# A change to a kernel

A Trainium2 kernel in raw Bass. Each change is traced through the code before it is run; then its result is given, and at the end why.

## The kernel

This version passes the check below. Parts that the changes do not touch are left out, as marked.

~~~python
from contextlib import ExitStack
import numpy as np
import concourse.bass as bass
from concourse import mybir
F32 = mybir.dt.float32
F32R = mybir.dt.float32r
BF16 = mybir.dt.bfloat16
I32 = mybir.dt.int32
ALU = mybir.AluOpType
ACT = mybir.ActivationFunctionType
P = 128
BATCH = 4
SEQ = 1024
HALF = 512
CH = SEQ // P
CPH = HALF // P
HID = 512
KT = HID // P
NSTATE = 16
DPG = P // NSTATE
NGRP = P // DPG
TAPS = 4
TOPK = SEQ // 2
GAMMA = 0.96875
EPS = 1e-5
TINY = 2.0 ** -126
UNITS = 2 * BATCH
COLS = {}
_at = 0
for _name, _n in [("w1_s", KT), ("w2_s", KT), ("h1_s", KT), ("h2_s", KT), ("w3_s", 1), ("theta", 1),
                  ("b_in", 2), ("conv_w", TAPS), ("conv_b", 1), ("D", 1), ("b_out", 1), ("b1", KT),
                  ("b2", 1), ("b_x", 2), ("A_log", NGRP), ("gamma_col", 1)]:
    COLS[_name] = slice(_at, _at + _n)
    _at += _n
NCOLS = _at
PERIODS = range(-1, UNITS + 1)
LEAD = NGRP // 2
NPLAIN = 3
NSTATES = 8
QUAD = 4
NBEATS = CH
NYNT = 2
def group_of(k):
    return k % QUAD * (NGRP // QUAD) + k // QUAD
def units(p):
    def within(t, first=0):
        return t if first <= t < UNITS else None
    return within(p - 2), within(p - 1), within(p), within(p + 1), within(p + 2, 1)
def scanned(p, s):
    u = p if s >= LEAD else p - 1
    return (u, (s - LEAD) % NGRP) if 0 <= u < UNITS else (None, None)
def after(p, s):
    return (p, s + 1) if s < NGRP - 1 else (p + 1, 0)
def slots(p):
    return range(NGRP if p < UNITS else LEAD + 3)
def chunk_at(u, pos):
    own = u % 2 * CPH
    return own + pos if pos < CPH else (own + pos) % CH
def compare_slots(u):
    return (-5, -4, -3, -2) + ((0, 0, 0, 0) if u == UNITS - 1 else (10, 10, 10, 10))
def rank_slots(u):
    return (1, 1, 1, 1, 1, 1, 1, 1) if u == UNITS - 1 else (5, 5, 7, 7, 12, 12, 12, 12)
def weights_slot(u):
    return 1 if u == UNITS - 1 else 12
def down_slots(u):
    return {UNITS - 1: (2, 2), UNITS - 2: (13, 13)}.get(u, (13, 14))
def update_slot(u):
    return {UNITS - 1: 3, UNITS - 2: 14}.get(u, 15)
L0_ACT = [("xnT", 0), ("q", 0)]
L0_DVE = [("scores", 0), ("outer", 0)]
L1_ACT = []
L1_DVE = []
# ... lines 73 to 96 left out
HIDDEN = [(k, t, m) for t in range(UNITS) for k in ("z", "h1", "h2") for m in range(KT)]
def done(order, job):
    return order.index(job) + 1
def program(nc, x_tok, x_feat, small, w_in0, h_w, w3T, retention_w, l1_w, w2_l1, conv_rows, decay_mask, gamma_row,
            identity, before_mask, spread, gather, out):
    with ExitStack() as ctx:
        def sb(name, shape, dt=F32):
            return ctx.enter_context(nc.sbuf_tensor(name, shape, dt))
        def ps(name, shape, dt=F32):
            return ctx.enter_context(nc.psum_tensor(name, shape, dt))
        def sem(name):
            return ctx.enter_context(nc.semaphore(name))
# ... lines 109 to 128 left out
        gat = sb("gat", [P, 2 * P // QUAD - DPG])
# ... lines 130 to 134 left out
        decay = sb("decay", [P, NGRP])
# ... lines 136 to 138 left out
        W_IN, W_B, W_C, W_R, W_OUT, W_1 = (lw[:, 0:2 * P], lw[:, 2 * P:3 * P], lw[:, 3 * P:4 * P],
                                           lw[:, 4 * P:5 * P], lw[:, 5 * P:6 * P], lw[:, 6 * P:])
        xt = sb("xt", [P, CH, P])
        xg = xt
        xr = sb("xr", [P, 2, SEQ])
# ... lines 144 to 164 left out
        A, B = (hidAh, hidAl), (hidBh, hidBl)
# ... lines 166 to 183 left out
        yg = Bt
        Ct = sb("Ct", [P, SEQ])
        gate = sb("gate", [P, SEQ])
        g1 = sb("g1", [P, SEQ])
        hs = sb("hs", [P, NSTATES, HALF])
        carry = sb("carry", [P, NGRP])
# ... lines 190 to 192 left out
        bank1a = ps("bank1a", [P, HALF])
        bank1d = ps("bank1d", [P, HALF])
        xbank = [ps(f"xbank{i}", [P, HALF]) for i in range(2)]
        ybank = ps("ybank", [P, HALF])
        x_tok_in = [sem(f"x_tok_in{i}") for i in range(2)]
        x_feat_in = [sem(f"x_feat_in{i}") for i in range(4)]
        stored = [sem(f"stored{i}") for i in range(4)]
# ... lines 200 to 242 left out
        l1_act_done = sem("l1_act_done")
        l1_dve_full = sem("l1_dve_full")
        l1_dve_done = sem("l1_dve_done")
# ... lines 246 to 257 left out
        ranked = sem("ranked")
        mod_ready = sem("mod_ready")
        g1_ready = sem("g1_ready")
        xs_full = sem("xs_full")
        xb_ready = sem("xb_ready")
        xs_done = sem("xs_done")
        carried = sem("carried")
        p_ready = sem("p_ready")
        y_full = sem("y_full")
        d_ready = sem("d_ready")
        yg_ready = sem("yg_ready")
        o_ready = sem("o_ready")
        NPARAM = 6
        NPARAM_L1 = 6
        hs_ = lambda t: slice(t % 2 * HALF, (t % 2 + 1) * HALF)
        ck = lambda c: slice(c * P, (c + 1) * P)
        chunks = lambda t: range(t % 2 * CPH, (t % 2 + 1) * CPH)
        cs_ = lambda t: slice(t % 2 * CPH, (t % 2 + 1) * CPH)
        x_of = lambda t: xr[:, t // 2 % 2, hs_(t)]
        step = lambda u, k: u * NGRP + k
        def scale(name, m=0):
            s = COLS[name].start + m
            return col[:, s:s + 1]
        raw_h = [fh[:].rearrange("p k t -> p (k t)"), hs[:, 0:KT].rearrange("p a t -> p (a t)")]
        raw_w12, raw_w3 = Bt[:], Ct[:, 0:KT * P]
        raw_spr = g1[:, 0:NGRP // 2 * P]
        raw_conv = gate[:, 0:TAPS * P].rearrange("p (k d) -> p k d", k=TAPS)
        FFN_WEIGHTS = [(raw_w12, w12h[:].rearrange("p a n -> p (a n)"), w12l[:].rearrange("p a n -> p (a n)"))]
        for i in range(2):
            FFN_WEIGHTS.append((raw_h[i], hTh[:, i].rearrange("p k n -> p (k n)"),
                                hTl[:, i].rearrange("p k n -> p (k n)")))
        FFN_WEIGHTS.append((raw_w3, w3h[:].rearrange("p k n -> p (k n)"), w3l[:].rearrange("p k n -> p (k n)")))
        block = ctx.enter_context(nc.Block())
        @block.sync
        def _(sp):
            def load_tok(t):
                if t >= 2:
                    sp.wait_ge(l0_dve_full, done(L0_DVE, ("outer", t - 2)))
                sp.dma_start(xt[:, cs_(t)], x_tok[t // 2][:, cs_(t)]).then_inc(x_tok_in[t % 2], 16)
            def load_feat(t):
                if t >= 4:
                    sp.wait_ge(stored[t % 4], t // 4 * 16)
                sp.dma_start(x_of(t), x_feat[t // 2][:, hs_(t)]).then_inc(x_feat_in[t % 4], 16)
            def store(t):
                sp.wait_ge(o_ready, t + 1)
                sp.dma_start(out[t // 2][:, hs_(t)], x_of(t)).then_inc(stored[t % 4], 16)
            load_tok(0)
            load_tok(1)
            sp.dma_start(ident[:], identity).then_inc(params, 16)
            sp.dma_start(col[:], small).then_inc(params, 16)
            sp.dma_start(w_qk, retention_w[:, 0:2]).then_inc(params, 16)
            sp.dma_start(w_v[:], retention_w[:, 2]).then_inc(params, 16)
            sp.dma_start(raw_w12, w_in0).then_inc(raw_loaded[0], 16)
            for i in range(2):
                sp.dma_start(raw_h[i], h_w[:, i]).then_inc(raw_loaded[1 + i], 16)
            sp.dma_start(raw_w3, w3T).then_inc(raw_loaded[3], 16)
            for t in range(4):
                load_feat(t)
            for t in range(2, 6):
                load_tok(t)
            store(0)
            load_feat(4)
            load_tok(6)
            store(1)
            load_feat(5)
            load_tok(7)
            store(2)
            load_feat(6)
            store(3)
            load_feat(7)
            for t in range(4, UNITS):
                store(t)
            for i in range(4):
                sp.wait_ge(stored[i], UNITS // 4 * 16)
        @block.gpsimd
        def _(pool):
            pool.memset(half_neg[:], -0.5).then_inc(consts_set, 1)
            pool.memset(mem[:, 0, :], 0.0).then_inc(consts_set, 1)
            pool.memset(ones[:], 1.0).then_inc(consts_set, 1)
            pool.memset(earlier[:, 0:HALF - P], 0.0).then_inc(earlier_ready, 1)
            pool.memset(earlier[:, HALF:], TINY).then_inc(earlier_ready, 1)
            def rstd_l0(t):
                c = cs_(t)
                pool.wait_ge(eps0, t + 1)
                pool.tensor_tensor(rstd0[:, c], ve0[:, c], half_neg[:, c], ALU.pow).then_inc(rstd0_ready, 1)
                pool.wait_ge(rstd0_ready, t + 1)
                pool.wait_ge(negmean0_ready, t + 1)
                pool.tensor_tensor(shift0[:, c], negmean0[:, c], rstd0[:, c], ALU.mult).then_inc(shift0_ready, 1)
            def rstd_l1(t):
                c = cs_(t)
                pool.wait_ge(eps1, t + 1)
                pool.tensor_tensor(rstd1[:, c], ve1[:, c], half_neg[:, c], ALU.pow).then_inc(rstd1_ready, 1)
                pool.wait_ge(rstd1_ready, t + 1)
                pool.wait_ge(negmean1_ready, t + 1)
                pool.tensor_tensor(shift1[:, c], negmean1[:, c], rstd1[:, c], ALU.mult).then_inc(shift1_ready, 1)
            def low_xn(t):
                pool.wait_ge(l0_act_done, done(L0_ACT, ("xnT", t)))
                pool.tensor_tensor(xnTl[:], xnT[:], xnTh[:, hs_(t)].bitcast(F32),
                                   ALU.subtract).then_inc(xn_low, 1)
            def scale_q(t):
                pool.wait_ge(l0_dve_full, done(L0_DVE, ("scores", t)))
                v = lambda a: a[:, hs_(t)].rearrange("p (c i) -> p c i", i=P)
                pool.tensor_tensor(v(qg), v(q), grow[:].rearrange("p (o i) -> p o i", o=1).broadcast_to([P, CPH, P]),
                                   ALU.mult).then_inc(qg_ready, 1)
            def low_hidden(kind, t, m):
                k = HIDDEN.index((kind, t, m))
                if kind == "z":
                    pool.wait_ge(z_high, t * KT + m + 1)
                else:
                    pool.wait_ge(l0_act_done, done(L0_ACT, (kind, t, m)))
                high, low = pair[kind, t % 2]
                pool.tensor_tensor(low[:, m, :], plain[:, k % NPLAIN, :], high[:, m, :].bitcast(F32),
                                   ALU.subtract).then_inc(hidden_low, 1)
            def add_residual(t):
                pool.wait_ge(l0_dve_done, done(L0_DVE, ("s", t)))
                pool.wait_ge(x_feat_in[t % 4], (t // 4 + 1) * 16)
                pool.tensor_tensor(x_of(t), x_of(t), g0[:, hs_(t)], ALU.add).then_inc(x1_ready, 1)
            def add_tokens(t):
                pool.wait_ge(l1_dve_done, done(L1_DVE, ("ffn", t)))
                pool.tensor_tensor(g1[:, hs_(t)], g1[:, hs_(t)], ynT[:, t % NYNT, :], ALU.add).then_inc(mod_ready, 1)
            def add_output(t):
                pool.wait_ge(l1_dve_done, done(L1_DVE, ("out", t)))
                pool.tensor_tensor(x_of(t), g1[:, hs_(t)], x_of(t), ALU.add).then_inc(o_ready, 1)
            def weigh_states(u, k):
                i = step(u, k)
                h = hs[:, i % NSTATES, :]
                if k == 0:
                    pool.wait_ge(l1_act_done, done(L1_ACT, ("C", u)))
                pool.wait_ge(xs_done, i + 1)
                if u % 2 == 0:
                    pool.tensor_copy(carry[:, k:k + 1], h[:, HALF - 1:HALF]).then_inc(carried, 1)
                    pool.wait_ge(carried, u // 2 * NGRP + k + 1)
                pool.tensor_tensor(h, h, Ct[:, hs_(u)], ALU.mult).then_inc(p_ready, 1)
            def slot(p, s):
                e, t, n, v, w = units(p)
                u, k = scanned(p, s)
                if n is not None and s == 0:
                    add_residual(n)
                if v is not None:
                    if 1 <= s < 1 + KT:
                        low_hidden("z", v, s - 1)
                    elif 6 <= s < 6 + KT:
                        low_hidden("h1", v, s - 6)
                if w is not None and s == 11:
                    low_xn(w)
                if v is not None and 11 <= s < 11 + KT:
                    low_hidden("h2", v, s - 11)
                if n is not None and s == 2:
                    rstd_l1(n)
                if w is not None and s == 8:
                    rstd_l0(w)
                if u is not None:
                    weigh_states(u, k)
                if v is not None and v > 0 and s == 5:
                    scale_q(v)
                if s == 4 and e is not None and e != UNITS - 2:
                    add_output(e)
                if t is not None and s == update_slot(t):
                    add_tokens(t)
                if t is not None and t >= UNITS - 2 and s == (9 if t == UNITS - 1 else 15):
                    add_output(t)
            pool.wait_ge(consts_set, 3)
            rstd_l0(0)
            for i in (1, 2):
                raw, high, low = FFN_WEIGHTS[i]
                pool.wait_ge(weight_high, i + 1)
                pool.tensor_tensor(low, raw, high.bitcast(F32), ALU.subtract).then_inc(weight_low_h, 1)
            low_xn(0)
            scale_q(0)
            pool.wait_ge(l1_params, 16 * NPARAM_L1)
            pool.tensor_scalar(earlier[:, HALF - P:HALF], tri, TINY, None, ALU.mult).then_inc(earlier_ready, 1)
            pool.tensor_tensor(w_conv[:], lw[:, 0:P].rearrange("p (o d) -> p o d", o=1).broadcast_to([P, TAPS, P]),
                               raw_conv, ALU.mult).then_inc(w_conv_ready, 1)
            for p in PERIODS:
                for s in slots(p):
                    slot(p, s)
        @block.scalar
        def _(act):
            act.dma_start(mask[:], decay_mask).then_inc(params, 16)
# ... lines 437 to 440 left out
            act.wait_ge(params, 16 * NPARAM)
            act.activation(theta1[:], col[:, COLS["theta"]], ACT.Exp, scale=0.0).then_inc(theta_ready, 1)
            act.activation(aexp[:], col[:, COLS["A_log"]], ACT.Exp).then_inc(aexp_ready, 1)
            act.wait_ge(aexp_ready, 1)
            act.activation(decay[:], aexp[:], ACT.Exp, scale=-1.0).then_inc(decay_ready, 1)
            def high_weights(i):
                raw, high, _ = FFN_WEIGHTS[i]
                act.wait_ge(raw_loaded[i], 16)
                act.activation(high, raw, ACT.Copy).then_inc(weight_high, 1)
            def full0(job):
                act.wait_ge(l0_act_full, done(L0_ACT, job))
                return bank0a[L0_ACT.index(job) % 2]
            def take1(job, out_ap, func=ACT.Copy, **kw):
                act.wait_ge(l1_act_full, done(L1_ACT, job))
                act.activation(out_ap, bank1a[:], func, **kw).then_inc(l1_act_done, 1)
            def plain_free(k):
                if k >= NPLAIN:
                    act.wait_ge(hidden_low, k - NPLAIN + 1)
            def hidden(kind, t, m):
                k = HIDDEN.index((kind, t, m))
                plain_free(k)
                bank = full0((kind, t, m))
                act.activation(plain[:, k % NPLAIN, :], bank[:], ACT.Gelu, scale=scale(kind + "_s", m))
                act.activation(pair[kind, t % 2][0][:, m, :], bank[:], ACT.Gelu,
                               scale=scale(kind + "_s", m)).then_inc(l0_act_done, 1)
            def z_silu(t, m):
                k = HIDDEN.index(("z", t, m))
                plain_free(k)
                bank = full0(("z1", t, m))
                act.activation(plain[:, k % NPLAIN, :], bank[:], ACT.Silu, scale=scale("w1_s", m)).then_inc(l0_act_done, 1)
            def z_round(t, m):
                k = HIDDEN.index(("z", t, m))
                if m % 2 == 0:
                    act.wait_ge(z2_done, t * 2 + m // 2 + 1)
                else:
                    act.wait_ge(l0_dve_done, done(L0_DVE, ("z2", t, m)))
                act.activation(pair["z", t % 2][0][:, m, :], plain[:, k % NPLAIN, :], ACT.Copy).then_inc(z_high, 1)
            def gate_l0(t):
                bank = full0(("w3", t))
                act.activation(g0[:, hs_(t)], bank[:], ACT.Silu, scale=scale("w3_s")).then_inc(l0_act_done, 1)
            def retention_in(t):
                bank = full0(("xnT", t))
                act.activation(xnT[:], bank[:], ACT.Copy)
                act.activation(xnTh[:, hs_(t)], bank[:], ACT.Copy).then_inc(l0_act_done, 1)
            def retention_q(t):
                bank = full0(("q", t))
                act.activation(q[:, hs_(t)], bank[:], ACT.Copy).then_inc(l0_act_done, 1)
            def take_u(t):
                bank = full0(("u", t))
                act.activation(u_sum[:, hs_(t)], bank[:], ACT.Copy).then_inc(l0_act_done, 1)
            def to_tokens(t):
                bank = full0(("tok", t))
                act.activation(yn[:].rearrange("p c d -> p (c d)"), bank[:], ACT.Copy).then_inc(l0_act_done, 1)
            def norm_l0(t):
                act.wait_ge(shift0_ready, t + 1)
                for c in chunks(t):
                    last = act.activation(xn[:, c, :], xt[:, c, :], ACT.Identity, bias=shift0[:, c:c + 1],
                                          scale=rstd0[:, c:c + 1])
                last.then_inc(xn_ready, 1)
                act.wait_ge(xn_ready, t + 1)
                act.activation(xg[:, cs_(t)], xn[:, cs_(t)], ACT.Copy, scale=scale("gamma_col")).then_inc(xg_ready, 1)
            def norm_l1(t):
                act.wait_ge(shift1_ready, t + 1)
                for j, c in enumerate(chunks(t)):
                    last = act.activation(yn[:, j, :], yn[:, j, :], ACT.Identity, bias=shift1[:, c:c + 1],
                                          scale=rstd1[:, c:c + 1])
                last.then_inc(yn_ready, 1)
            def take_scores(t):
                if t >= 2:
                    act.wait_ge(beats_ready, (t - 1) * CH)
                take1(("score", t), srow[:, hs_(t)])
            def score_columns(t):
                act.wait_ge(l1_act_full, done(L1_ACT, ("score_col", t)))
                act.activation(scol[:, t // 2 % 2, cs_(t)], bank1a[:].rearrange("p (c i) -> p c i", i=P)[:, :, 0],
                               ACT.Copy).then_inc(l1_act_done, 1)
            def sigmoid_half(b):
                act.wait_ge(l1_act_done, done(L1_ACT, ("score", 2 * b + 1)))
                if b > 0:
                    act.wait_ge(o_ready, 2 * b)
                act.activation(g1[:], srow[:], ACT.Tanh, scale=0.5).then_inc(tanh_ready, 1)
                act.wait_ge(tanh_ready, b + 1)
                act.activation(g1[:], g1[:], ACT.Copy, bias=0.5, scale=0.5).then_inc(sig_ready, 1)
            def take_gate(t):
                take1(("gate", t), gate[:, hs_(t)], ACT.Silu, bias=scale("b_in", 1))
            def convolved(t):
                if t == 0:
                    act.wait_ge(b_conv_step, 5)
                    act.wait_ge(w_conv_ready, 1)
                if t >= 2:
                    act.wait_ge(yg_ready, t - 1)
                take1(("conv", t), xc[:, hs_(t)], ACT.Silu, bias=b_conv[:, 0:1])
                act.wait_ge(l1_act_done, done(L1_ACT, ("conv", t)))
                for half in range(2):
                    rows = slice(half * P // 2, (half + 1) * P // 2)
                    last = act.activation(xpair[rows, half, hs_(t)], xc[rows, hs_(t)], ACT.Copy)
                last.then_inc(x_high, 1)
            def take_B(t):
                if t >= 2:
                    act.wait_ge(l1_dve_full, done(L1_DVE, ("out", t - 2)))
                take1(("B", t), Bt[:, hs_(t)], ACT.Identity, bias=scale("b_x", 0))
            def take_C(t):
                if t >= 2:
                    act.wait_ge(p_ready, step(t - 1, 0))
                take1(("C", t), Ct[:, hs_(t)], ACT.Identity, bias=scale("b_x", 1))
            def mod_up(t, m):
                bank = full0(("ffn", t, m))
                act.activation(fh[:, m, :], bank[:], ACT.Gelu_apprx_tanh, bias=scale("b1", m)).then_inc(l0_act_done, 1)
            def mod_gate(t):
                act.wait_ge(mod_ready, t + 1)
                act.activation(g1[:, hs_(t)], g1[:, hs_(t)], ACT.Silu).then_inc(g1_ready, 1)
            def slot(p, s):
                e, t, n, v, w = units(p)
# ... lines 553 to 624 left out
        def _(pe):
            def open0a(job):
                i = L0_ACT.index(job)
                if i >= 2:
                    pe.wait_ge(l0_act_done, i - 1)
                return bank0a[i % 2]
            def open0d(job):
                i = L0_DVE.index(job)
                if i >= 1:
                    pe.wait_ge(l0_dve_done, i)
                return bank0d
            def open1a(job):
                i = L1_ACT.index(job)
                if i >= 1:
                    pe.wait_ge(l1_act_done, i)
                return bank1a
            def open1d(job):
                i = L1_DVE.index(job)
                if i >= 1:
                    pe.wait_ge(l1_dve_done, i)
                return bank1d
            def retention_in(t):
                pe.wait_ge(xn_ready, t + 1)
                bank = open0a(("xnT", t))
                for j, c in enumerate(chunks(t)):
                    last = pe.transpose(bank[:, ck(j)], xn[:, c, :], ident[:])
                last.then_inc(l0_act_full, 1)
            def retention_q(t):
                bank = open0a(("q", t))
                pe.wait_ge(l0_act_done, done(L0_ACT, ("xnT", t)))
                pe.matmul(bank[:], qk[:], xnT[:], start=True, stop=True).then_inc(l0_act_full, 1)
            def scores(t):
                bank = open0d(("scores", t))
                pe.wait_ge(l0_act_done, done(L0_ACT, ("q", t)))
                for j, c in enumerate(chunks(t)):
                    last = pe.matmul(bank[:, ck(j)], xnT[:, ck(j)], q[:, ck(c)], start=True, stop=True)
                last.then_inc(l0_dve_full, 1)
            def outer(t):
                pe.wait_ge(xg_ready, t + 1)
                bank = open0d(("outer", t))
                for j, c in enumerate(chunks(t)):
                    last = pe.matmul(bank[:, ck(j)], xg[:, c, :], xn[:, c, :], start=True, stop=True)
                last.then_inc(l0_dve_full, 1)
            def retention_out(t):
                bank = open0a(("u", t))
                pe.wait_ge(qg_ready, t + 1)
                pe.wait_ge(l0_dve_done, done(L0_DVE, ("outer", t)))
                for j, c in enumerate(chunks(t)):
                    pe.matmul(bank[:, ck(j)], xn[:, c, :], sc[:, c, :], start=True, stop=False)
                    last = pe.matmul(bank[:, ck(j)], mem[:, c, :], qg[:, ck(c)], start=False, stop=True)
                last.then_inc(l0_act_full, 1)
            def value(t):
                bank = open0d(("s", t))
                pe.wait_ge(l0_act_done, done(L0_ACT, ("u", t)))
                pe.matmul(bank[:], w_v[:], u_sum[:, hs_(t)], start=True, stop=True).then_inc(l0_dve_full, 1)
            def rest(exact):
                def split_product(bank, terms, start=True, stop=True):
                    passes = []
                    for wh, wl, xh, xl in terms:
                        passes += [(wh, xh), (wh, xl)] if exact else [(wh, xh), (wh, xl), (wl, xh)]
                    for n, (w, x) in enumerate(passes):
                        last = pe.matmul(bank[:], w, x, start=(start and n == 0), stop=(stop and n == len(passes) - 1))
                    return last
                def z1(t, m):
                    pe.wait_ge(xn_low, t + 1)
                    bank = open0a(("z1", t, m))
                    split_product(bank, [(w12h[:, 0, ck(m)], w12l[:, 0, ck(m)], xnTh[:, hs_(t)],
                                          xnTl[:])]).then_inc(l0_act_full, 1)
                def z2(t, m):
                    pe.wait_ge(xn_low, t + 1)
                    if m % 2 == 0:
                        if m > 0:
                            pe.wait_ge(z2_done, t * 2 + m // 2)
                        elif t > 1:
                            pe.wait_ge(l1_act_done, done(L1_ACT, ("score_col", t - 2)))
                        bank = bank1a
                    else:
                        bank = open0d(("z2", t, m))
                    split_product(bank, [(w12h[:, 1, ck(m)], w12l[:, 1, ck(m)], xnTh[:, hs_(t)],
                                          xnTl[:])]).then_inc(z2_full if m % 2 == 0 else l0_dve_full, 1)
                def split_ready(kind, t, m):
                    pe.wait_ge(hidden_low, HIDDEN.index((kind, t, m)) + 1)
# ... lines 707 to 717 left out
                def ffn_out(t):
                    bank = open0a(("w3", t))
                    high, low = pair["h2", t % 2]
                    for kt in range(KT):
                        split_ready("h2", t, kt)
                        last = split_product(bank, [(w3h[:, kt, :], w3l[:, kt, :], high[:, kt, :], low[:, kt, :])],
                                             kt == 0, kt == KT - 1)
                    last.then_inc(l0_act_full, 1)
                def to_tokens(t):
                    bank = open0a(("tok", t))
                    pe.wait_ge(x1_ready, t + 1)
                    for j in range(CPH):
                        last = pe.transpose(bank[:, ck(j)], x_of(t)[:, ck(j)], ident[:])
                    last.then_inc(l0_act_full, 1)
                def norm_to_features(t):
                    bank = open1a(("xnT", t))
                    pe.wait_ge(z2_done, min(t + 2, UNITS) * 2)
                    pe.wait_ge(yn_ready, t + 1)
                    for j in range(CPH):
                        last = pe.transpose(bank[:, ck(j)], yn[:, j, :], ident[:])
                    last.then_inc(l1_act_full, 1)
                def project(job, t, w):
                    bank = open1a((job, t))
                    pe.wait_ge(l1_act_done, done(L1_ACT, ("xnT", t)))
                    pe.matmul(bank[:], w, ynT[:, t % NYNT, :], start=True, stop=True).then_inc(l1_act_full, 1)
                def convolve(t, taps):
                    if TAPS - 1 in taps:
                        open1a(("conv", t))
                        pe.wait_ge(l1_act_done, done(L1_ACT, ("xnT", t)))
                        if t == 0:
                            pe.wait_ge(w_conv_ready, 1)
# ... lines 749 to 760 left out
                def project_x(job, t, w):
                    bank = open1a((job, t))
                    pe.wait_ge(l1_act_done, done(L1_ACT, ("conv", t)))
                    pe.matmul(bank[:], w, xc[:, hs_(t)], start=True, stop=True).then_inc(l1_act_full, 1)
                def score_column(t):
                    bank = open1a(("score_col", t))
                    pe.wait_ge(l1_act_done, done(L1_ACT, ("score", t)))
                    for j, c in enumerate(chunks(t)):
                        last = pe.transpose(bank[:, ck(j)], srow[:, ck(c)], ident[:])
                    last.then_inc(l1_act_full, 1)
                def rank(u, pos):
                    r = u * CH + pos
                    if pos == 0:
                        open1d(("rank", u))
                    pe.wait_ge(beats_ready, r + 1)
                    pe.matmul(bank1d[:], ones[:], beats[:, r % NBEATS, :], start=(pos == 0),
                              stop=(pos == CH - 1)).then_inc(l1_dve_full if pos == CH - 1 else ranked, 1)
                def mod_up(t, m):
                    bank = open0a(("ffn", t, m))
                    pe.wait_ge(l1_act_done, done(L1_ACT, ("xnT", t)))
                    pe.matmul(bank[:], W_1[:, ck(m)], ynT[:, t % NYNT, :], start=True, stop=True).then_inc(l0_act_full, 1)
                def mod_down(t, tiles):
                    if 0 in tiles:
                        open1d(("ffn", t))
                        pe.wait_ge(l0_act_done, done(L0_ACT, ("ffn", t, KT - 1)))
                    for kt in tiles:
                        last = pe.matmul(bank1d[:], w2l[:, kt, :], fh[:, kt, :], start=(kt == 0), stop=(kt == KT - 1))
                    if KT - 1 in tiles:
                        last.then_inc(l1_dve_full, 1)
                def spread_x(u, k):
                    i = step(u, k)
                    half, at = divmod(group_of(k), NGRP // 2)
                    if k == 0:
                        pe.wait_ge(x_low, u + 1)
                    if i >= 2:
                        pe.wait_ge(xs_done, i - 1)
                    pe.matmul(xbank[i % 2][:], spr[:, at, :], xpair[:, half, hs_(u)], start=True,
                              stop=True).then_inc(xs_full, 1)
                def gather_y(u, quad):
                    if quad == 0 and u > 0:
                        pe.wait_ge(yg_ready, u)
                    pe.wait_ge(p_ready, step(u, QUAD * (quad + 1)))
                    if quad == 0:
                        pe.wait_ge(d_ready, 1)
                        pe.matmul(ybank[:], d_diag[:], xc[:, hs_(u)], start=True, stop=False)
                    at = P // QUAD - DPG * (quad + 1)
                    for j in range(QUAD):
                        rows = slice(j * P // QUAD, (j + 1) * P // QUAD)
                        pe.matmul(ybank[rows, :], gat[:, at:at + P // QUAD], hs[:, step(u, QUAD * quad + j) % NSTATES, :],
                                  start=False, stop=(quad == NGRP // QUAD - 1)).then_inc(y_full, 1)
                def project_out(t):
                    bank = open1d(("out", t))
                    pe.wait_ge(yg_ready, t + 1)
                    pe.matmul(bank[:], W_OUT, yg[:, hs_(t)], start=True, stop=True).then_inc(l1_dve_full, 1)
                def slot(p, s):
                    e, t, n, v, w = units(p)
                    u, k = scanned(p, s)
                    u_next, k_next = scanned(*after(p, s))
                    if u_next is not None:
                        spread_x(u_next, k_next)
                    if t is not None:
                        for pos in range(CH):
                            if rank_slots(t)[pos] == s:
                                rank(t, pos)
                    if v is not None and s < KT:
                        z1(v, s)
                    if s == 1 and t is not None:
                        gather_y(t, 1)
                    if v is not None and s < KT:
# ... lines 830 to 858 left out
                        elif s == 7:
                            project("score", n, W_R)
                        elif s == 8:
                            score_column(n)
                    if s == 8 and t is not None:
                        gather_y(t, 3)
                    if v is not None and s == 9:
                        retention_out(v)
                    if t is not None:
                        for i in range(2):
                            if down_slots(t)[i] == s:
                                mod_down(t, (2 * i, 2 * i + 1))
                    if v is not None and 10 <= s < 10 + KT:
                        hidden("h2", v, s - 10)
                    if w is not None and s == 10:
                        retention_in(w)
                    if s == 12 and n is not None:
                        gather_y(n, 0)
                    if t is not None and t >= UNITS - 2 and s == (9 if t == UNITS - 1 else 15):
                        project_out(t)
                    if n is not None and s >= 14:
                        mod_up(n, 2 * (s - 14))
                        mod_up(n, 2 * (s - 14) + 1)
                    if v is not None and s == 15:
                        ffn_out(v)
                        value(v)
                for p in PERIODS:
                    for s in slots(p):
                        slot(p, s)
            pe.wait_ge(wk_ready, 1)
            pe.matmul(bank0d[:, 0:P], w_qk[:, 0, :], wk_th, start=True, stop=True).then_inc(qk_full, 1)
            pe.wait_ge(qk_ready, 1)
            retention_in(0)
            retention_q(0)
            scores(0)
            outer(0)
            pe.wait_ge(consts_set, 3)
            pe.wait_ge(l1_params, 16 * NPARAM_L1)
            pe.wait_ge(inexact_ready, 1)
            pe.matmul(bank1a[:, 0:len(FFN_WEIGHTS)], ones[:], inexact_b[:], start=True, stop=True).then_inc(inexact_full, 1)
            pe.wait_ge(inexact_known, 1)
            has_low = pe.value_load(inexact_i[0:1, 0:1], min_val=0, max_val=P * len(FFN_WEIGHTS))
# ... lines 901 to 905 left out
        def _(dve):
            def full0(job):
                dve.wait_ge(l0_dve_full, done(L0_DVE, job))
            def full1(job):
                dve.wait_ge(l1_dve_full, done(L1_DVE, job))
            def stats_l0(t):
                dve.wait_ge(x_tok_in[t % 2], (t // 2 + 1) * 16)
# ... lines 913 to 921 left out
                dve.wait_ge(aggr0, t + 1)
                dve.tensor_scalar(ve0[:, c], mv0[:, c, 1], EPS, None, ALU.add).then_inc(eps0, 1)
                dve.tensor_scalar(negmean0[:, c], mv0[:, c, 0], -1.0, None, ALU.mult).then_inc(negmean0_ready, 1)
            def mask_scores(t):
                full0(("scores", t))
                dve.tensor_tensor(sc[:, cs_(t), :], bank0d[:].rearrange("p (c i) -> p c i", i=P),
                                  mask[:].rearrange("p (o i) -> p o i", o=1).broadcast_to([P, CPH, P]),
                                  ALU.mult).then_inc(l0_dve_done, 1)
            def memory(t):
                steps = [(j, c) for j, c in enumerate(chunks(t)) if c < CH - 1]
                full0(("outer", t))
                for j, c in steps:
                    if j > 0:
                        dve.wait_ge(mem_step, t // 2 * (CH - 3) + (c if c < CPH else c - 1))
                    elif c > 0:
                        dve.wait_ge(l0_dve_done, done(L0_DVE, ("outer", t - 1)))
                    last = dve.scalar_tensor_tensor(mem[:, c + 1, :], mem[:, c, :], GAMMA ** P, bank0d[:, ck(j)],
                                                    ALU.mult, ALU.add)
                    last.then_inc(l0_dve_done if (j, c) == steps[-1] else mem_step, 1)
            def z_product(t, m):
                k = HIDDEN.index(("z", t, m))
                if m % 2 == 0:
                    dve.wait_ge(z2_full, t * 2 + m // 2 + 1)
                else:
                    full0(("z2", t, m))
                dve.wait_ge(l0_act_done, done(L0_ACT, ("z1", t, m)))
                dve.scalar_tensor_tensor(plain[:, k % NPLAIN, :], (bank1a if m % 2 == 0 else bank0d)[:],
                                         scale("w2_s", m), plain[:, k % NPLAIN, :],
                                         ALU.mult, ALU.mult).then_inc(z2_done if m % 2 == 0 else l0_dve_done, 1)
            def residual_l0(t):
                full0(("s", t))
                dve.wait_ge(l0_act_done, done(L0_ACT, ("w3", t)))
                dve.tensor_tensor(g0[:, hs_(t)], bank0d[:], g0[:, hs_(t)], ALU.mult).then_inc(l0_dve_done, 1)
            def stats_l1(t):
                dve.wait_ge(l0_act_done, done(L0_ACT, ("tok", t)))
# ... lines 957 to 965 left out
                dve.wait_ge(aggr1, t + 1)
                dve.tensor_scalar(ve1[:, c], mv1[:, c, 1], EPS, None, ALU.add).then_inc(eps1, 1)
                dve.tensor_scalar(negmean1[:, c], mv1[:, c, 0], -1.0, None, ALU.mult).then_inc(negmean1_ready, 1)
            def conv_biases():
                dve.tensor_scalar(b_taps[:], col[:, COLS["conv_w"]], scale("b_in"), -1.0, ALU.mult,
                                  ALU.mult).then_inc(b_conv_step, 1)
                dve.wait_ge(b_conv_step, 1)
                dve.tensor_copy(b_edge[:, 2:3], b_taps[:, 0:1]).then_inc(b_conv_step, 1)
                dve.wait_ge(b_conv_step, 2)
                for k in (1, 2):
                    dve.tensor_tensor(b_edge[:, 2 - k:3 - k], b_edge[:, 3 - k:4 - k], b_taps[:, k:k + 1],
                                      ALU.add).then_inc(b_conv_step, 1)
                    dve.wait_ge(b_conv_step, 2 + k)
                dve.tensor_tensor(b_taps[:, 3:4], b_edge[:, 0:1], b_taps[:, 3:4], ALU.add).then_inc(b_taps_summed, 1)
                dve.wait_ge(b_taps_summed, 1)
                dve.tensor_tensor(b_conv[:], scale("conv_b"), b_taps[:, 3:4], ALU.subtract).then_inc(b_conv_step, 1)
            def low_x(t):
                dve.wait_ge(x_high, t + 1)
                for half in range(2):
                    rows = slice(half * P // 2, (half + 1) * P // 2)
                    other = slice((1 - half) * P // 2, (2 - half) * P // 2)
                    last = dve.tensor_tensor(xpair[other, half, hs_(t)], xc[rows, hs_(t)],
                                             xpair[rows, half, hs_(t)].bitcast(F32), ALU.subtract)
                last.then_inc(x_low, 1)
            def compare(u, pos):
                r, c = u * CH + pos, chunk_at(u, pos)
                dve.wait_ge(l1_act_done, done(L1_ACT, ("score_col", u // 2 * 2 + c // CPH)))
                if u > 0 and pos < CH - 1:
                    dve.wait_ge(ranked, (u - 1) * (CH - 1) + pos + 1)
                elif u > 0:
                    full1(("rank", u - 1))
                s_i = scol[:, u // 2 % 2, c:c + 1]
                row = srow[:, hs_(u)]
                bt = beats[:, r % NBEATS, :]
                j = c - u % 2 * CPH
                if not 0 <= j < CPH:
                    dve.tensor_scalar(bt, row, s_i, None, ALU.is_le if j < 0 else ALU.is_lt).then_inc(beats_ready, 1)
                    return
                if r == 0:
                    dve.wait_ge(earlier_ready, 3)
                at = HALF - P - j * P
                dve.scalar_tensor_tensor(bt, row, s_i, earlier[:, at:at + HALF],
                                         ALU.subtract, ALU.is_lt).then_inc(beats_ready, 1)
            def token_weights(t):
                dve.wait_ge(sig_ready, t // 2 + 1)
                full1(("rank", t))
                dve.scalar_tensor_tensor(g1[:, hs_(t)], bank1d[:], float(TOPK), g1[:, hs_(t)],
                                         ALU.is_lt, ALU.mult).then_inc(l1_dve_done, 1)
            def mod_update(t):
                full1(("ffn", t))
                dve.wait_ge(l1_dve_done, done(L1_DVE, ("rank", t)))
                dve.scalar_tensor_tensor(g1[:, hs_(t)], bank1d[:], scale("b2"), g1[:, hs_(t)],
                                         ALU.add, ALU.mult).then_inc(l1_dve_done, 1)
            def times_b(u, k):
                i = step(u, k)
                if k == 0:
                    dve.wait_ge(l1_act_done, done(L1_ACT, ("B", u)))
                dve.wait_ge(xs_full, i + 1)
                dve.tensor_tensor(xbank[i % 2][:], xbank[i % 2][:], Bt[:, hs_(u)], ALU.mult).then_inc(xb_ready, 1)
            def scan(u, k):
                i = step(u, k)
                gr = group_of(k)
                if i >= NSTATES:
                    dve.wait_ge(y_full, i - NSTATES + 1)
                if u % 2 == 1:
                    dve.wait_ge(carried, u // 2 * NGRP + k + 1)
                dve.wait_ge(xb_ready, i + 1)
                dve.tensor_tensor_scan(hs[:, i % NSTATES, :], decay[:, gr:gr + 1].broadcast_to([P, HALF]), xbank[i % 2][:],
                                       0.0 if u % 2 == 0 else carry[:, k:k + 1], ALU.mult, ALU.add).then_inc(xs_done, 1)
            def gate_y(t):
                dve.wait_ge(y_full, step(t + 1, 0))
                dve.wait_ge(l1_act_done, done(L1_ACT, ("gate", t)))
                dve.tensor_tensor(yg[:, hs_(t)], ybank[:], gate[:, hs_(t)], ALU.mult).then_inc(yg_ready, 1)
            def output(t):
                full1(("out", t))
                dve.wait_ge(g1_ready, t + 1)
                dve.scalar_tensor_tensor(g1[:, hs_(t)], bank1d[:], scale("b_out"), g1[:, hs_(t)],
                                         ALU.add, ALU.mult).then_inc(l1_dve_done, 1)
            def slot(p, s):
                e, t, n, v, w = units(p)
                u, k = scanned(p, s)
                if u is not None:
                    times_b(u, k)
                if n is not None:
                    if s == 0:
                        residual_l0(n)
                    elif s == 2:
                        stats_l1(n)
                    elif s == 6:
                        low_x(n)
                if u is not None:
                    scan(u, k)
                if s == 4 and e is not None and e != UNITS - 2:
                    output(e)
                if v is not None and s < KT:
                    z_product(v, s)
                if v is not None and v > 0:
                    if s == 2:
                        mask_scores(v)
                    elif s == 4:
                        memory(v)
                if t is not None:
                    for pos in range(CH):
                        if compare_slots(t)[pos] == s:
                            compare(t, pos)
                    if s == weights_slot(t):
                        token_weights(t)
                    if s == (8 if t == UNITS - 1 else 9):
                        gate_y(t)
                    if s == update_slot(t):
                        mod_update(t)
                    if t >= UNITS - 2 and s == (9 if t == UNITS - 1 else 15):
                        output(t)
                if n is not None:
                    for pos in range(CPH):
                        if compare_slots(n)[pos] + NGRP == s:
                            compare(n, pos)
                if w is not None:
                    if s == 7:
                        stats_l0(w)
            dve.wait_ge(consts_set, 3)
            stats_l0(0)
            dve.wait_ge(params, 16 * NPARAM)
            dve.wait_ge(theta_ready, 1)
            dve.tensor_scalar(wk_th, w_qk[:, 1, :], theta1[:, 0:1], theta1[:, 0:1], ALU.mult, ALU.mult).then_inc(wk_ready, 1)
            dve.wait_ge(qk_full, 1)
            dve.tensor_copy(qk[:], bank0d[:, 0:P]).then_inc(qk_ready, 1)
            def low_weights(i):
                raw, high, low = FFN_WEIGHTS[i]
                if i in (1, 2):
                    dve.wait_ge(weight_low_h, i)
                else:
                    dve.wait_ge(weight_high, i + 1)
                    dve.tensor_tensor(low, raw, high.bitcast(F32), ALU.subtract).then_inc(weight_low, 1)
                    dve.wait_ge(weight_low, 1 if i == 0 else 2)
                dve.tensor_reduce(inexact[:, i:i + 1], low.bitcast(F32), mybir.AxisListType.X, ALU.max,
                                  apply_absolute_value=True).then_inc(inexact_step, 1)
            low_weights(0)
            mask_scores(0)
# ... lines 1105 to 1109 left out
            dve.wait_ge(inexact_full, 1)
            dve.tensor_reduce(inexact[:, 0:1], bank1a[:, 0:len(FFN_WEIGHTS)], mybir.AxisListType.X, ALU.add).then_inc(inexact_step, 1)
            dve.wait_ge(inexact_step, len(FFN_WEIGHTS) + 1)
            dve.tensor_copy(inexact_i[:], inexact[:, 0:1]).then_inc(inexact_known, 1)
# ... lines 1114 to 1128 left out
        for part in range(2):
# ... lines 1130 to 1136 left out
def kernel(**inputs):
# ... lines 1138 to 1142 left out
    def columns(v):
        return v.reshape(-1, P).T
    def k_tiles(w):
        return w.reshape(-1, P, w.shape[1]).transpose(1, 0, 2)
# ... lines 1147 to 1171 left out
    for name, value in arrays.items():
        arrays[name] = np.ascontiguousarray(value)
        aps[name] = nc.dram_tensor(name, arrays[name].shape, mybir.dt.from_np(arrays[name].dtype),
                                   kind="ExternalInput").ap()
    out = nc.dram_tensor("out", (BATCH, P, SEQ), F32, kind="ExternalOutput").ap()
# ... lines 1177 to 1180 left out
~~~

## The check

Each version is built for the chip and then run in the instruction-level simulator with its race detector on. The run must end, and the outputs must be finite and agree with the reference within bounds. A version can fail by a data race, a semaphore race, a deadlock, NaN or inf, wrong values, a read of memory that it has not written, or a refusal by the build. The simulator fills memory that was never written with NaN and refuses most reads of bytes that still belong to an earlier tile.

## Change 1, to the kernel above

~~~diff
--- before.py
+++ after.py
@@ -25,6 +25,8 @@
 EPS = 1e-5
 TINY = 2.0 ** -126
 UNITS = 2 * BATCH
+LAST = UNITS * NGRP - 1
+MIDDLE = HALF // 2 - 1
 COLS = {}
 _at = 0
 for _name, _n in [("w1_s", KT), ("w2_s", KT), ("h1_s", KT), ("h2_s", KT), ("w3_s", 1), ("theta", 1),
@@ -273,6 +275,8 @@
         ck = lambda c: slice(c * P, (c + 1) * P)
         chunks = lambda t: range(t % 2 * CPH, (t % 2 + 1) * CPH)
         cs_ = lambda t: slice(t % 2 * CPH, (t % 2 + 1) * CPH)
+        half_of = lambda h: slice(h * MIDDLE, MIDDLE + h * (HALF - MIDDLE))
+        quarter = lambda h: slice(HALF + h * MIDDLE, HALF + MIDDLE + h * (HALF - MIDDLE))
         x_of = lambda t: xr[:, t // 2 % 2, hs_(t)]
         step = lambda u, k: u * NGRP + k
         def scale(name, m=0):
@@ -325,10 +329,13 @@
             load_feat(6)
             store(3)
             load_feat(7)
-            for t in range(4, UNITS):
+            for t in range(4, UNITS - 1):
                 store(t)
+            for h in range(2):
+                sp.wait_ge(o_ready, UNITS + h)
+                sp.dma_start(out[BATCH - 1][:, quarter(h)], xr[:, (BATCH - 1) % 2, quarter(h)]).then_inc(stored[3], 16)
             for i in range(4):
-                sp.wait_ge(stored[i], UNITS // 4 * 16)
+                sp.wait_ge(stored[i], UNITS // 4 * 16 + (16 if i == 3 else 0))
         @block.gpsimd
         def _(pool):
             pool.memset(half_neg[:], -0.5).then_inc(consts_set, 1)
@@ -384,6 +391,12 @@
                 if k == 0:
                     pool.wait_ge(l1_act_done, done(L1_ACT, ("C", u)))
                 pool.wait_ge(xs_done, i + 1)
+                if i == LAST:
+                    for part in range(2):
+                        pool.wait_ge(xs_done, i + 1 + part)
+                        pool.tensor_tensor(h[:, half_of(part)], h[:, half_of(part)], Ct[:, quarter(part)],
+                                           ALU.mult).then_inc(p_ready, 1)
+                    return
                 if u % 2 == 0:
                     pool.tensor_copy(carry[:, k:k + 1], h[:, HALF - 1:HALF]).then_inc(carried, 1)
                     pool.wait_ge(carried, u // 2 * NGRP + k + 1)
@@ -414,8 +427,8 @@
                     add_output(e)
                 if t is not None and s == update_slot(t):
                     add_tokens(t)
-                if t is not None and t >= UNITS - 2 and s == (9 if t == UNITS - 1 else 15):
-                    add_output(t)
+                if e == UNITS - 2 and s == 0:
+                    add_output(e)
             pool.wait_ge(consts_set, 3)
             rstd_l0(0)
             for i in (1, 2):
@@ -799,15 +812,29 @@
                 def gather_y(u, quad):
                     if quad == 0 and u > 0:
                         pe.wait_ge(yg_ready, u)
-                    pe.wait_ge(p_ready, step(u, QUAD * (quad + 1)))
+                    pe.wait_ge(p_ready, min(step(u, QUAD * (quad + 1)), LAST))
                     if quad == 0:
                         pe.wait_ge(d_ready, 1)
                         pe.matmul(ybank[:], d_diag[:], xc[:, hs_(u)], start=True, stop=False)
                     at = P // QUAD - DPG * (quad + 1)
-                    for j in range(QUAD):
+                    last_quad = step(u, QUAD * (quad + 1)) - 1 == LAST
+                    for j in range(QUAD - 1 if last_quad else QUAD):
                         rows = slice(j * P // QUAD, (j + 1) * P // QUAD)
                         pe.matmul(ybank[rows, :], gat[:, at:at + P // QUAD], hs[:, step(u, QUAD * quad + j) % NSTATES, :],
                                   start=False, stop=(quad == NGRP // QUAD - 1)).then_inc(y_full, 1)
+                    if last_quad:
+                        rows = slice((QUAD - 1) * P // QUAD, P)
+                        for part in range(2):
+                            pe.wait_ge(p_ready, LAST + 1 + part)
+                            pe.matmul(ybank[rows, half_of(part)], gat[:, at:at + P // QUAD],
+                                      hs[:, LAST % NSTATES, half_of(part)], start=False, stop=(part == 1)).then_inc(y_full, 1)
+                def project_last():
+                    open1d(("out", UNITS - 1))
+                    pe.wait_ge(l1_act_done, done(L1_ACT, ("score_col", UNITS - 1)))
+                    for part in range(2):
+                        pe.wait_ge(yg_ready, UNITS + part)
+                        pe.matmul((bank1d, bank1a)[part][:, half_of(part)], W_OUT, yg[:, quarter(part)], start=True,
+                                  stop=True).then_inc(l1_dve_full, 1)
                 def project_out(t):
                     bank = open1d(("out", t))
                     pe.wait_ge(yg_ready, t + 1)
@@ -874,8 +901,10 @@
                         retention_in(w)
                     if s == 12 and n is not None:
                         gather_y(n, 0)
-                    if t is not None and t >= UNITS - 2 and s == (9 if t == UNITS - 1 else 15):
+                    if t == UNITS - 2 and s == 15:
                         project_out(t)
+                    if t == UNITS - 1 and s == 9:
+                        project_last()
                     if n is not None and s >= 14:
                         mod_up(n, 2 * (s - 14))
                         mod_up(n, 2 * (s - 14) + 1)
@@ -1030,12 +1059,39 @@
                 if u % 2 == 1:
                     dve.wait_ge(carried, u // 2 * NGRP + k + 1)
                 dve.wait_ge(xb_ready, i + 1)
+                if i == LAST:
+                    state = hs[:, i % NSTATES, :]
+                    for part in range(2):
+                        first = carry[:, k:k + 1]
+                        if part == 1:
+                            dve.wait_ge(xs_done, i + 1)
+                            first = state[:, MIDDLE:MIDDLE + 1]
+                        at = slice(part * (MIDDLE + 1), (part + 1) * (MIDDLE + 1))
+                        dve.tensor_tensor_scan(state[:, at], decay[:, gr:gr + 1].broadcast_to([P, MIDDLE + 1]),
+                                               xbank[i % 2][:, at], first, ALU.mult, ALU.add).then_inc(xs_done, 1)
+                    return
                 dve.tensor_tensor_scan(hs[:, i % NSTATES, :], decay[:, gr:gr + 1].broadcast_to([P, HALF]), xbank[i % 2][:],
                                        0.0 if u % 2 == 0 else carry[:, k:k + 1], ALU.mult, ALU.add).then_inc(xs_done, 1)
             def gate_y(t):
                 dve.wait_ge(y_full, step(t + 1, 0))
                 dve.wait_ge(l1_act_done, done(L1_ACT, ("gate", t)))
                 dve.tensor_tensor(yg[:, hs_(t)], ybank[:], gate[:, hs_(t)], ALU.mult).then_inc(yg_ready, 1)
+            def finish_last():
+                t = UNITS - 1
+                dve.wait_ge(l1_act_done, done(L1_ACT, ("gate", t)))
+                dve.wait_ge(y_full, LAST + 2)
+                for part in range(2):
+                    dve.tensor_tensor(yg[:, quarter(part)], ybank[:, half_of(part)], gate[:, quarter(part)],
+                                      ALU.mult).then_inc(yg_ready, 1)
+                dve.wait_ge(g1_ready, t + 1)
+                for part in range(2):
+                    dve.wait_ge(l1_dve_full, done(L1_DVE, ("out", t)) + part)
+                    dve.scalar_tensor_tensor(g1[:, quarter(part)], (bank1d, bank1a)[part][:, half_of(part)], scale("b_out"),
+                                             g1[:, quarter(part)], ALU.add, ALU.mult).then_inc(l1_dve_done, 1)
+                    dve.wait_ge(l1_dve_done, done(L1_DVE, ("out", t)) + part)
+                    dve.wait_ge(o_ready, t)
+                    x_half = xr[:, (BATCH - 1) % 2, quarter(part)]
+                    dve.tensor_tensor(x_half, g1[:, quarter(part)], x_half, ALU.add).then_inc(o_ready, 1)
             def output(t):
                 full1(("out", t))
                 dve.wait_ge(g1_ready, t + 1)
@@ -1070,12 +1126,14 @@
                             compare(t, pos)
                     if s == weights_slot(t):
                         token_weights(t)
-                    if s == (8 if t == UNITS - 1 else 9):
+                    if t == UNITS - 1 and s == 8:
+                        finish_last()
+                    elif t < UNITS - 1 and s == 9:
                         gate_y(t)
                     if s == update_slot(t):
                         mod_update(t)
-                    if t >= UNITS - 2 and s == (9 if t == UNITS - 1 else 15):
-                        output(t)
+                    if t == UNITS - 1 and s == 0:
+                        output(e)
                 if n is not None:
                     for pos in range(CPH):
                         if compare_slots(n)[pos] + NGRP == s:
~~~

### Trace

1. The hunks in order.
 - Constants: `LAST` = 8*16-1 = 127, `MIDDLE` = 255.
 - Slices: `half_of` gives 0:255 and 255:512; `quarter` gives 512:767 and 767:1024.
 - SP: the store of unit 7 becomes two DMAs on `o_ready` 8 and 9, with `stored[3]` ending at 48.
 - Pool: step 127's product is split, adding a `p_ready` count; `add_output(6)` moves to period 8 slot 0, and `add_output(7)` is gone.
 - PE: the last `gather_y` matmul is split (`ybank`, `y_full`); `project_last` uses `bank1d` and `bank1a`.
 - DVE: scan 127 is split (`hs`, `xs_done`); `finish_last` takes over gating, output and the final add; `output(6)` moves to period 8 slot 0.

2. Does the split scan start its second part from the right value? Part 0 covers columns 0:256 from `carry[:, 15:16]`, and part 1 covers 256:512 from `state[:, 255:256]`. The DVE waits `xs_done` 128 first, which the Trainium skill's Vector page requires for a same-engine read after write. Pool part 0 multiplies only 0:255, so column 255 is still the raw state. Pool part 1 (255:512) waits `xs_done` 129, after the DVE has read column 255. The overlap by one column is what makes this safe. The moved-out carry copy applied to even `u` only, and here u = 7. Waits on `carried` (64), `y_full` (120) and `xb_ready` (128) stay ahead of the branch.

3. `Ct[:, quarter(part)]` matches `hs_(7)` = 512:1024 column for column; its wait on ("C", 7) came at k = 0. `spread_x` needs at most `xs_done` 126, so the extra increment misleads nobody.

4. Counts in `gather_y`. For u = 6, quad 3, min(112, 127) = 112. For u = 7, quad 2, 124. For u = 7, quad 3, min(128, 127) = 127, so j = 0..2 read states 124..126, which are complete. Then `p_ready` 128 permits state columns 0:255 and 129 permits 255:512. Pool increments in that order. PE reading 0:255 of slot 7 overlaps DVE and Pool only on disjoint columns.

5. `y_full` is 124 before quad 3, 127 after three matmuls, then 128 and 129. `finish_last` waits `LAST + 2` = 129, so no DVE read of `ybank` meets a PE write. Part 0 carries `stop=False` on rows 96:128, columns 0:255. Could that leave the value unfinished? The PSUM page of the Trainium skill says `last_mm` behaves as 0, and both parts accumulate with `start=False` on bits set by the full-width `d_diag` matmul; the sums are complete.

6. `yg_ready` is 7 after `gate_y(6)`; `finish_last` makes it 8 and 9, and `project_last` waits 8 and 9. While PE reads `yg` 512:767, DVE writes 767:1024. `yg` aliases `Bt`, whose last reader `times_b(7, 15)` completed before scan 127 passed `xb_ready` 128.

7. Is `bank1a` free for part 1? PE waits for ("score_col", 7) to be taken. In period 8, n, v and w are all None, so no further layer projection is issued. The order list is among the lines left out, but `z2` reuses `bank1a` on exactly the score-column wait, and the printed slot issues nothing for that bank after `score_column` at s = 8. `norm_to_features(7)` waited `z2_done` 16, covering the DVE readers. The two parts sit in different tensors, so DVE reading `bank1d` while PE writes `bank1a` is no bank conflict. Each part is its own start and stop group, and only the written columns are read.

8. `output(6)` now runs in period 8 slot 0, where t = 7 and e = 6. PE's `project_out(6)` is still period 7 slot 15, and PE's next use of `bank1d`, `rank(7, 0)`, is period 8 slot 1. DVE's `token_weights(7)` is slot 1 too. So consumption remains out 6, rank 7, ffn 7, out 7. Before it in slot 0, DVE runs `scan(7, 8)`, needing `y_full` 113 from `gather_y(7, 0)` in period 7 slot 12, and compares 4..7, needing rank 6. None needs output 6. Pool's `add_output(6)` follows `weigh_states(7, 8)`, which needs that same scan. No cycle appears.

9. The end of period 8: slots run 0..10. Step 127 is slot 7 (k = (7-8)%16 = 15), gather is PE slot 8, `project_last` PE slot 9. DVE stays inside `finish_last` at slot 8, waiting for PE slot 9. Does PE need later DVE work first? `spread_x` is None at slots 8 and 9, because `scanned(8, 9)` gives u = 8; `mod_down(7)` was slot 2. The waits are on `yg_ready`, already issued by DVE. `g1_ready` 8 comes from ACT after Pool's `add_tokens(7)` at slot 3; ACT's slot lines are left out, but `mod_gate` itself waits only on `mod_ready`.

10. `l1_dve_full` reaches done(out, 7), then one more; the DVE waits on both values in order. Each `g1` write is followed by a wait on `l1_dve_done` before `x_half` reads it. Operands are one PSUM tensor plus SBUF, or two SBUF tensors from partition 0, so the engine accepts them.

11. Who wrote `x_half` before DVE takes over Pool's old job? `xr[:, 1, 512:1024]` is `x_of(7)`, written by `add_residual(7)`. PE `to_tokens(7)` waited `x1_ready` 8 and read it, ACT took that bank, and DVE's `stats_l1(7)` waits for ACT's ("tok", 7). Thus both the write and PE's read precede the DVE add.

12. Is `o_ready` ambiguous with two incrementing engines? Pool gives 1..7, the seventh being `add_output(6)` (slot 4 excludes e = 6, so it is not repeated). DVE waits `o_ready` 7 before adding 8 and 9. SP's waits 8 and 9 therefore have one meaning, and each DMA reads its own quarter. `sigmoid_half` needs at most 6, before these.

13. `stored[3]`: store 3 gives 16, which `load_feat(7)` consumed earlier; two final DMAs give 48. The final wait for i = 3 is 32 + 16 = 48, so in-flight sharing is harmless: only the full total is awaited. `out[3]` columns are covered 512:767 and 767:1024.

14. Weighing: the riskiest access is scan part 1 reading column 255 while Pool multiplies the first part in place; `half_of(0)` stopping at 255 together with Pool's wait on `xs_done` 129 closes it. Next is `bank1a` reuse, closed by the score-column wait. Dtypes of some left-out operands are not visible. No printed line yields a fault, so the forecast is a pass.

Verdict before the run: it passes the check (chance of passing: 87 in 100).

### Result

The version passed the check. It also gave the right result on a Trainium2 chip.

## Why change 1 passed

A near version failed with a data race:

~~~text
RaceCondition: Single-core race (core 0)
WRITE(hs) without proper synchronization with prior op READ(hs) which is DVE instruction #636, but this WRITE is only synchronized with DVE instructions through #635.
Prior Instruction I-8264 : DVE TensorScalarPtr wait:S[xs_done]>=128 out=[dt.float32@hs_set+3840:[[4096, 128], [1, 256]]] in=[dt.float32@decay_set+15:[[16, 128], [0, 256]], dt.float32@hs_set+3839:[[4096, 128], [1, 1]], dt.float32@xbank1_set+256:[[512, 128], [1, 256]]] op0=AluOpType.mult reverse0=False op1=AluOpType.add reverse1=False apply_transpose=False is_tensor_scalar_addr=False is_scalar_tensor_tensor=True is_tensor_tensor_scan=True negate_second_output=False  update:S[xs_done]++1
[cut]
~~~

From that version to this one (the hunks that bear on the fault; 3 others are left out):

~~~diff
--- before.py
+++ after.py
@@ -27,4 +27,5 @@
 UNITS = 2 * BATCH
 LAST = UNITS * NGRP - 1
+MIDDLE = HALF // 2 - 1
 COLS = {}
 _at = 0
@@ -275,6 +276,6 @@
         chunks = lambda t: range(t % 2 * CPH, (t % 2 + 1) * CPH)
         cs_ = lambda t: slice(t % 2 * CPH, (t % 2 + 1) * CPH)
-        quarter = lambda h: slice(HALF + h * HALF // 2, HALF + (h + 1) * HALF // 2)
-        half_of = lambda h: slice(h * HALF // 2, (h + 1) * HALF // 2)
+        half_of = lambda h: slice(h * MIDDLE, MIDDLE + h * (HALF - MIDDLE))
+        quarter = lambda h: slice(HALF + h * MIDDLE, HALF + MIDDLE + h * (HALF - MIDDLE))
         x_of = lambda t: xr[:, t // 2 % 2, hs_(t)]
         step = lambda u, k: u * NGRP + k
@@ -1064,8 +1066,8 @@
                         if part == 1:
                             dve.wait_ge(xs_done, i + 1)
-                            first = state[:, HALF // 2 - 1:HALF // 2]
-                        dve.tensor_tensor_scan(state[:, half_of(part)], decay[:, gr:gr + 1].broadcast_to([P, HALF // 2]),
-                                               xbank[i % 2][:, half_of(part)], first, ALU.mult,
-                                               ALU.add).then_inc(xs_done, 1)
+                            first = state[:, MIDDLE:MIDDLE + 1]
+                        at = slice(part * (MIDDLE + 1), (part + 1) * (MIDDLE + 1))
+                        dve.tensor_tensor_scan(state[:, at], decay[:, gr:gr + 1].broadcast_to([P, MIDDLE + 1]),
+                                               xbank[i % 2][:, at], first, ALU.mult, ALU.add).then_inc(xs_done, 1)
                     return
                 dve.tensor_tensor_scan(hs[:, i % NSTATES, :], decay[:, gr:gr + 1].broadcast_to([P, HALF]), xbank[i % 2][:],
~~~

The tightest point is column 255 of the last state: the second scan reads it through `first = state[:, MIDDLE:MIDDLE + 1]` while Pool multiplies the first part in place. `half_of(0)` ends at `MIDDLE` = 255, so Pool's first product covers columns 0 to 254. Column 255 falls in the second product, which waits `xs_done` 129, raised when the scan that read the column is complete.

In the near version `half_of(0)` was 0:256, and Pool's first product waited only for `xs_done` 128, raised by the first scan. The message shows the prior read: I-8264 waits `xs_done` >= 128, writes at `hs_set+3840` and reads one element at `hs_set+3839`. Slot 7 starts at 7*512 = 3584, so these are columns 256 and 255. The unordered WRITE is known only to follow DVE #635, while #636 did the read. The writing instruction is cut from the message; it is likely Pool's first product.

The deciding rule is visible in the code and the message: an in-place write on another engine must wait for the last reader, not only for the producer. The Trainium skill's architecture page agrees that engines are ordered only by semaphores. The near version on a chip: not run. There, Pool could replace the carried state before the scan took it.

The trace in hindsight. The forecast was right. Step 2 decided it: it found the reader of column 255, the wait for `xs_done` 129 and the product ending at 255, which is the difference from the near version. Recounted: step 127 uses slot 7, `carried` 64, `y_full` 120 and then 129, `p_ready` 127 to 129, `o_ready` 7 to 9, `stored[3]` 48; all agree. Steps 7 and 8 rested partly on the left-out job orders, and step 9 on ACT's left-out slot lines; the pass settles these doubts for the simulator, and the right result on the chip agrees for that run.

To carry over. When a scan is split so that its second part starts from the last column of the first, and another engine overwrites the first part in place, check that the write to that column waits for the second scan and not only for the first.
